# A change to a kernel

A Trainium2 kernel in raw Bass for eight cores. Each change is traced through the code before it is run; then its result is given, and at the end why.

## The inputs

From the reference program:

~~~python
kernel_name = 'mk_hybrid_d1_jaxref_1024_8b525a'
~~~

The reference program's inputs, by name, type and shape, before any split over the cores:

~~~text
L0_attn_a_x: float32 [8, 2048, 1024]
L0_attn_a_w_q: float32 [1024, 1024]
L0_attn_a_w_k: float32 [1024, 1024]
L0_attn_a_w_v: float32 [1024, 1024]
L0_attn_a_w_o: float32 [1024, 1024]
L0_attn_b_Wq: float32 [1024, 1024]
L0_attn_b_Wk: float32 [1024, 1024]
L0_attn_b_Wv: float32 [1024, 1024]
L0_attn_b_Wo: float32 [1024, 1024]
L0_ffn_router_w: float32 [16, 1024]
L0_ffn_correction_bias: float32 [16]
L0_ffn_gate_w: float32 [16, 1024, 256]
L0_ffn_up_w: float32 [16, 1024, 256]
L0_ffn_down_w: float32 [16, 256, 1024]
L0_ffn_shared_gate_w: float32 [2048, 1024]
L0_ffn_shared_up_w: float32 [2048, 1024]
L0_ffn_shared_down_w: float32 [1024, 2048]
~~~

## The kernel

This version passes the check below. Parts that the changes do not touch are left out, as marked.

~~~python
import numpy as np
import ml_dtypes
import concourse.bass as bass
import concourse.mybir as mybir
from concourse.bass_utils import run_bass_kernel_spmd
F32 = mybir.dt.float32
BF16 = mybir.dt.bfloat16
I32 = mybir.dt.int32
AF = mybir.ActivationFunctionType
ALU = mybir.AluOpType
AX = mybir.AxisListType
BF = ml_dtypes.bfloat16
S = 2048
H = 1024
NT = 16
CC = 8
NH = 16
DH = 64
QC = 512
NE = 16
WINDOW = 256
NBLK = 80
NSEQ = 4
SEQ = NBLK // NSEQ
LEAD = 44
SKIP = 4096.0
MAGIC = 12582912.0
ATTN_QK = ("aq", "ak", "bq", "bk")
ATTN_VO = ("av", "ao", "bv", "bo")
def _blocked(wt):
    c, f = wt.shape
    return np.ascontiguousarray(
        wt.reshape(c // 128, 128, f // 128, 128).transpose(2, 1, 0, 3)).reshape(f // 128, 128, c)
def host_prep(ins):
# ... lines 35 to 71 left out
        for kt, lo, hi in segs:
# ... lines 73 to 75 left out
    cf = np.zeros((128, 280), np.float32)
# ... lines 77 to 79 left out
    cf[:, 257] = -0.5
    cf[:, 258:274] = f32["L0_ffn_correction_bias"][None, :]
    cf[:, 274] = 1e-5
    d["cf"] = cf
    cb = np.zeros((128, 416), BF)
    cb[:, 0:128] = np.eye(128).astype(BF)
    cb[0:64, 128] = 1.0
# ... lines 87 to 91 left out
def group_steps(a, qc):
    if a:
        far = [("ones" if kt > 4 * qc else "full", [(kt, 0, QC)]) for kt in range(NT) if not 4 * qc <= kt < 4 * qc + 4]
        diag = [("diag", [(4 * qc + r, 0, QC)]) for r in range(4)]
        return far[:6] + diag + far[6:]
    out = []
    for j, segs in enumerate((((-2, 0, 128), (1, 128, 512)), ((-1, 0, 256), (2, 256, 512)), ((0, 0, 384), (3, 384, 512)))):
        out.append((j, [(4 * qc + kt, lo, hi) for kt, lo, hi in segs if 4 * qc + kt >= 0]))
    return out if qc else [out[2], out[0], out[1]]
def attn_steps(a):
    out = []
    for p in range(CC):
        for qc in range(4):
            g = group_steps(a, qc)
            for j, (kind, segs) in enumerate(g):
                out.append((p, qc, j, j == 0, j == len(g) - 1, kind, segs))
    return out
def attn_walk(a, ahead, steps):
    per = 64 if a else 12
    for p in range(ahead):
        for u in range(8):
            yield "mm", (p, u, 0, 8)
            for i in range(3):
                yield "rope", (p, u, i)
        if p == 0:
            for i in range(5):
                yield "chain", (p, i)
    pending = []
    total = len(steps)
    for n in range(total + 2):
# ... lines 122 to 125 left out
            yield "mask", n - 1
        if n >= 2:
            yield "values", n - 2
            for _ in range(1 if a else 2):
                if pending:
                    yield pending.pop(0)
            if steps[n - 2][4]:
                g = 4 * steps[n - 2][0] + steps[n - 2][1]
                yield "copyout", g
                pending += [("recip", (g, i)) for i in range(4)] + [("finish", g)]
        if p + ahead < CC and n < total:
            if a and k < 48:
                u, r = k // 6, k % 6
# ... lines 139 to 141 left out
                u, r = (k - 6) // 6, (k - 6) % 6
                if r % 2 == 0:
                    yield "rope", (p + 1, u, r // 2)
        if p + 1 < CC and n < total:
            if a and k >= 54 and k % 2 == 0:
                yield "chain", (p + 1, (k - 54) // 2)
            if not a and k < 5:
                yield "chain", (p + 1, k)
        if not a and p + ahead < CC and n < total:
            lo, hi = 64 * k // 12, 64 * (k + 1) // 12
            for m in range(lo, hi):
                yield "mm", (p + ahead, m // 8, m % 8, m % 8 + 1)
                if m % 8 == 7:
                    for i in range(3):
                        yield "rope", (p + ahead, m // 8, i)
    for ev in pending:
        yield ev
def build_nc():
    nc = bass.Bass("TRN2", target_bir_lowering=False)
    ap = {}
    def din(name, shape, dtype=F32):
        ap[name] = nc.dram_tensor(name, list(shape), dtype, kind="ExternalInput").ap()
# ... lines 164 to 175 left out
    yout = nc.dram_tensor("y", [S, H], F32, kind="ExternalOutput").ap()
    def scratch(name, shape, dtype):
        return nc.dram_tensor(name, list(shape), dtype, kind="Internal").ap()
# ... lines 179 to 181 left out
    wbf = scratch("wbf", (NE * 128, 6144), BF16)
    cf = nc.alloc_sbuf_tensor("cf_sb", [128, 280], F32)
    cb = nc.alloc_sbuf_tensor("cb_sb", [128, 416], BF16)
    identf, iota, pcol, neghalf = cf[:, 0:128], cf[:, 128:256], cf[:, 256:257], cf[:, 257:258]
    cbias, epsc = cf[:, 258:274], cf[:, 274:275]
    identb, sel32, maska, ltri = cb[:, 0:128], cb[:, 128:160], cb[:, 160:288], cb[:, 288:416]
    ones = nc.alloc_sbuf_tensor("ones", [128, 128], BF16)
    neg16 = nc.alloc_sbuf_tensor("neg16", [2, 128], F32)
    rw = nc.alloc_sbuf_tensor("rw_sb", [128, 128], BF16)
    w4 = nc.alloc_sbuf_tensor("w4", [128, 64], F32)
    slot_i = nc.alloc_sbuf_tensor("slot_i", [128, 64], I32)
    tok_i = nc.alloc_sbuf_tensor("tok_i", [128, NBLK], I32)
    wrow_i = nc.alloc_sbuf_tensor("wrow_i", [128, NBLK], I32)
    stats = nc.alloc_sbuf_tensor("stats", [128, 12], F32)
    mv = nc.alloc_sbuf_tensor("mv", [128, 4], F32)
    rstd = nc.alloc_sbuf_tensor("rstd", [128, 4], F32)
    nmax = nc.alloc_sbuf_tensor("nmax", [128, 2], F32)
    nred = nc.alloc_sbuf_tensor("nred", [2, 1], F32)
    bias = nc.alloc_sbuf_tensor("bias", [128, 2], F32)
    base = (nc.sbuf_base + 63) // 64 * 64
    assert base + 202 * 1024 <= nc.sbuf_top, (base, nc.sbuf_top)
    def at(name, shape, dtype, kb):
        return nc.alloc_sbuf_tensor_at(name, list(shape), dtype, offset=base + int(kb * 1024))
    XT = at("XT", (128, CC * S), BF16, 0)
    V = at("V", (128, NT * H), BF16, 32)
    WVO = at("WVO", (128, CC * H), BF16, 64)
    xt = [at(f"xt{i}", (128, H), F32, 80 + 4 * i) for i in range(3)]
    xn = [at(f"xn{i}", (128, H), BF16, 92 + 2 * i) for i in range(2)]
    AO = at("AO", (128, CC * S), BF16, 170)
    E = [at(f"E{i}", (128, 1024), BF16, 96 + 2 * i) for i in range(4)]
# ... lines 212 to 216 left out
    Q = [at(f"Q{i}", (128, S), BF16, 122 + 8 * i) for i in range(3)]
    K = [at(f"K{i}", (128, S), BF16, 126 + 8 * i) for i in range(3)]
    rp1 = at("rp1", (128, QC), F32, 146)
    rp2 = at("rp2", (128, QC), F32, 148)
    sq = at("sq", (128, 2 * S), BF16, 154)
    den = at("den", (128, QC), F32, 162)
    num = at("num", (128, QC), F32, 164)
    rcp = at("rcp", (128, QC), F32, 166)
    SL = [at(f"SL{i}", (128, 6144), BF16, 32 + 12 * i) for i in range(NSEQ)]
    XG = [at(f"XG{i}", (128, H), BF16, 80 + 2 * i) for i in range(3)]
    XGT = [at(f"XGT{i}", (128, H), BF16, 86 + 2 * i) for i in range(2)]
# ... lines 228 to 230 left out
    Y = [at(f"Y{i}", (128, H), BF16, 92 + 2 * i) for i in range(2)]
    SGU = [at(f"SGU{i}", (128, 2048), BF16, 96 + 4 * i) for i in range(2)]
    ssil = [at(f"ssil{i}", (128, QC), BF16, 104 + i) for i in range(2)]
    G = [at(f"G{i}", (128, H), BF16, 96 + 2 * i) for i in range(5)]
    G16 = [at(f"G16_{i}", (128, H), BF16, 32 + 2 * i) for i in range(16)]
    HH = at("HH", (128, NT * 2048), BF16, 106)
    SD = at("SDW", (128, 16 * H), BF16, 170)
    rt = {n: at(f"rt_{n}", (128, 256), F32, 32 + i) for i, n in enumerate(
        ("sc", "sb", "msk", "cnt", "ctm", "w", "pre", "cna", "cnb", "slot", "eq"))}
    rg = {n: at(f"rg_{n}", (128, 64), F32, 43 + 0.25 * i) for i, n in enumerate(
        ("gs", "gct", "gtm", "gm", "s1", "s2", "s3", "blk", "row", "sl4", "ta"))}
    re_ = {n: at(f"re_{n}", (128, 16), F32, 46 + 0.0625 * i) for i, n in enumerate(
        ("wsum", "nb", "ca", "cb", "tot"))}
    top8 = at("top8", (128, NT * 8), F32, 47)
    mskb = at("mskb", (128, 256), BF16, 47.5)
    ebl = at("ebl", (128, NBLK * 16), F32, 48)
    eb = at("eb", (128, NBLK), F32, 53)
    eq80 = at("eq80", (128, NBLK), F32, 53.5)
    rowhot = [at(f"rowhot{i}", (128, 512), BF16, 54 + i) for i in range(2)]
    blkeq = at("blkeq", (128, 4 * NBLK), BF16, 56)
    marks = [at(f"marks{i}", (128, 4 * 160), BF16, 57 + 1.25 * i) for i in range(2)]
    tokf = at("tokf", (128, NBLK), F32, 60)
    PP = [nc.alloc_psum_tensor(f"PP{i}", [128, 1024], F32) for i in range(4)]
    P = [PP[i // 2][:, (i % 2) * QC:(i % 2 + 1) * QC] for i in range(8)]
    PB = [PP[i // 2].bitcast(BF16)[:, (i % 2) * 1024:(i % 2 + 1) * 1024] for i in range(8)]
    def sems(*names):
        return {n: nc.alloc_semaphore(n) for n in names}
    ts = sems("const", "fill", "wvo", "rwl", "xl0", "xl1", "xl2", "xs0", "xs1", "xs2", "ad", "cm", "st", "mvs", "eps",
              "rs", "xns", "xd0", "xd1", "tr", "te", "vp", "va", "vd", "lg", "pr", "g0", "g1", "g2", "g3", "g4", *[f"g{i}" for i in range(5, 16)], "cast")
    ATT = ("w0", "w1", "cs", "u", "ra", "ue", "rb", "qk", "sqs", "cn", "cr", "ct", "cx", "cbm", "bia",
           "sc", "ex", "mk", "pv", "ev", "rc", "ao")
    FFN = ("gs0", "gs1", "sdl", "gate", "up", "si", "mu", "sig", "self", "msk", "pfx", "hot", "mark", "tok",
# ... lines 263 to 265 left out
        def __init__(self, a):
            self.a = a
            self.k = 0 if a else 1
            self.ahead = 1 if a else 2
            self.s = sems(*[("a_" if a else "b_") + n for n in ATT])
            self.s = {n[2:]: v for n, v in self.s.items()}
            self.steps = attn_steps(a)
            self.n = len(self.steps)
            self.wq, self.wk = ("aq", "ak") if a else ("bq", "bk")
            self.wo = "ao" if a else "bo"
            self.te0 = 0 if a else 32
        def walk(self):
            return attn_walk(self.a, self.ahead, self.steps)
    TA, TB = Attn(True), Attn(False)
    fs = sems(*["f_" + n for n in FFN])
    fs = {n[2:]: v for n, v in fs.items()}
    TOTAL = dict(gs0=128, gs1=128, sdl=256, gate=64, up=64, si=64, mu=64, sig=1, self=0, msk=1, pfx=1, hot=0,
                 mark=16, tok=3, xg0=27 * 16, xg1=27 * 16, xg2=26 * 16, ws0=320, ws1=320, ws2=320, ws3=320,
                 xt=80, xe=80, gu=80, sl=80, hm=80, ht=80, he=80, bd=80, ya=80, yb=80, ys0=640, ys1=640)
    def row_slot(q):
        if q < 64:
            return G[q % 5], ts[f"g{q % 5}"], 16 * (q // 5 + 1)
        k = (q - 64) % 16
        return G16[k], ts[f"g{k}"], 16 * ((q - 64) // 16 + 1 + len([m for m in range(64) if m % 5 == k]))
    def stored(n):
        return len([m for m in range(16, n + 1) if m % 3 == n % 3])
# ... lines 292 to 296 left out
        def load(t):
            n = 16 * ph + t
            k = n % 3
            if n >= 3:
                if n - 3 >= 16:
                    e.wait_ge(ts[f"xs{k}"], 16 * stored(n - 3))
                if n - 3 < 64:
                    e.wait_ge(ts["xns"], n - 2)
            if ph >= 2:
                e.wait_ge(ts[f"xs{(n - 16) % 3}"], 16 * stored(n - 16))
            src = xres[ph - 1] if ph else xres[0]
            e.dma_start(out=xt[k][:], in_=src[t * 128:(t + 1) * 128, :]).then_inc(ts[f"xl{k}"], 16)
# ... lines 309 to 324 left out
    def tensor_tiles(e, ph):
        if ph == 0:
            e.wait_ge(ts["const"], 32)
        if ph in (1, 3):
            T = (TA, TB)[ph // 2]
# ... lines 330 to 429 left out
    def scalar_tiles(e, ph):
        for t in range(NT + 4):
            n = 16 * ph + t
            if ph in (0, 2) and t >= 4:
                vt = 16 * (ph // 2) + t - 4
                e.wait_ge(ts["vp"], 2 * vt + 1)
                e.copy(V[:, (t - 4) * H:(t - 4) * H + QC], P[6]).then_inc(ts["va"], 1)
            if 2 <= t < NT + 2:
                m = n - 2
                e.wait_ge(ts["tr"], m + 1)
                dst = XT[:].rearrange("p (c s) -> p c s", c=CC)[:, :, (t - 2) * 128:(t - 1) * 128]
                e.copy(dst, PB[4].rearrange("p (c s) -> p c s", c=CC)).then_inc(ts["te"], 1)
    def gpsimd_rstd(e, n):
        e.wait_ge(ts["mvs"], n + 1)
        if n >= 2:
            e.wait_ge(ts["xns"], n - 1)
        r = rstd[:, n % 2:n % 2 + 1]
        e.tensor_tensor(r, mv[:, 2 * (n % 2) + 1:2 * (n % 2) + 2], epsc, ALU.add).then_inc(ts["eps"], 1)
        e.wait_ge(ts["eps"], n + 1)
        e.tensor_tensor(r, r, neghalf, ALU.pow).then_inc(ts["rs"], 1)
    def tensor_attn(e, T):
# ... lines 451 to 453 left out
        def fill(bank, sem, count):
            e.wait_ge(*read_by[bank])
            read_by[bank] = (sem, count)
        for ev, d in T.walk():
            if ev == "mm":
# ... lines 459 to 462 left out
                if lo == 0:
                    e.wait_ge(ts["te"], T.te0 + 4 * qc + 4)
                    if u == 0:
                        e.wait_ge(s[f"w{p % 2}"], 32 * (p // 2 + 1))
# ... lines 467 to 474 left out
                    mm.then_inc(s["u"], 1)
            elif ev == "chain":
                p, i = d
                if i == 0:
                    e.wait_ge(s["sqs"], 8 * p + 8)
                    if p == 0:
                        e.wait_ge(ts["const"], 32)
                        e.wait_ge(ts["fill"], 2)
                    for z in range(2):
                        fill(6 + z, s["cr"], 2 * p + z + 1)
                        for j in range(4):
                            mm = e.matmul(P[6 + z][32 * j:32 * j + 32, :], sel32,
                                          sq[:, z * S + j * QC:z * S + j * QC + QC],
                                          start=True, stop=True, tile_position=(0, 32 * j))
                        mm.then_inc(s["cn"], 1)
                elif i == 2:
                    e.wait_ge(s["cr"], 2 * p + 2)
                    fill(6, s["cx"], p + 1)
                    e.transpose(P[6][0:2, 0:128], nmax[:], identf).then_inc(s["ct"], 1)
                elif i == 4:
                    e.wait_ge(s["cx"], p + 1)
                    fill(7, s["bia"], p + 1)
                    e.matmul(P[7][:, 0:1], neg16[:], nred[:], start=True, stop=True).then_inc(s["cbm"], 1)
            elif ev == "scores":
                n = d
                p, qc, j, first, last, kind, segs = T.steps[n]
                b = 2 * (n % 2)
                if first and qc == 0:
                    e.wait_ge(s["qk"] if a else s["ue"], 8 * (p + 1))
                if n >= 2:
                    e.wait_ge(s["ex"], n - 1)
# ... lines 506 to 557 left out
    def scalar_attn(e, T):
        s, a = T.s, T.a
        for ev, d in T.walk():
            if ev == "scores":
                n = d
                p, qc, j, first, last, kind, segs = T.steps[n]
                if first and qc == 0:
                    e.wait_ge(s["bia"], p + 1)
                e.wait_ge(s["sc"], n + 1)
                if n >= 4:
                    e.wait_ge(s["pv"], n - 3)
                lo = segs[0][1]
                e.activation(E[n % 4][:].rearrange("p (h q) -> p h q", h=2)[:, :, lo:QC],
                             PP[n % 2][:].rearrange("p (h q) -> p h q", h=2)[:, :, lo:QC], AF.Exp,
                             bias=bias[:, p % 2:p % 2 + 1], scale=0.125).then_inc(s["ex"], 1)
            elif ev == "rope" and not a and d[2] == 0:
                p, u, i = d
                n = 8 * p + u
                e.wait_ge(s["u"], n + 1)
                dst = (Q, K)[u % 2][p % 3][:, (u // 2) * QC:(u // 2 + 1) * QC]
                e.copy(dst, P[6 + n % 2]).then_inc(s["ue"], 1)
            elif ev == "copyout" and not a:
                g = d
                e.wait_ge(s["pv"], 12 * (g // 4) + 3 * (g % 4) + 3)
                if g:
                    e.wait_ge(s["ao"], g)
                e.copy(den[:], P[5]).then_inc(s["ev"], 1)
                e.copy(num[:], P[4]).then_inc(s["ev"], 1)
    def vector_attn(e, T):
        s, a = T.s, T.a
        masks = 0
        cut = []
        e.wait_ge(s["cs"], 32 if a else 16)
        for ev, d in T.walk():
            if ev == "rope":
# ... lines 593 to 597 left out
                if i == 0 and a:
                    e.wait_ge(s["u"], n + 1)
                    if n:
                        e.wait_ge(s["qk"], n)
                    e.tensor_mul(rp1[:], pb, csc[:, qc * QC:(qc + 1) * QC]).then_inc(s["ra"], 1)
                    e.stream_shuffle(rp2[:], pb, [(z + 16) % 32 for z in range(32)]).then_inc(s["ue"], 1)
                elif i == 1 and a:
                    e.wait_ge(s["ue"], n + 1)
                    e.tensor_mul(rp2[:], rp2[:], css[:, qc * QC:(qc + 1) * QC]).then_inc(s["rb"], 1)
                    e.wait_ge(s["ra"], n + 1)
                    e.wait_ge(s["rb"], n + 1)
                    e.tensor_add(dst, rp1[:], rp2[:]).then_inc(s["qk"], 1)
                elif i == 2:
                    if a:
                        e.wait_ge(s["qk"], n + 1)
                    else:
                        e.wait_ge(s["ue"], n + 1)
                    if u == 0 and p:
                        e.wait_ge(s["cn"], 2 * p)
                    e.tensor_mul(sq[:, (u % 2) * S + qc * QC:(u % 2) * S + (qc + 1) * QC], dst, dst).then_inc(s["sqs"], 1)
            elif ev == "chain":
                p, i = d
                if i == 1:
                    for z in range(2):
                        e.wait_ge(s["cn"], 2 * p + z + 1)
                        if p:
                            e.wait_ge(s["ct"], p)
                        e.tensor_reduce(nmax[:, z:z + 1], P[6 + z], AX.X, ALU.max).then_inc(s["cr"], 1)
                elif i == 3:
                    e.wait_ge(s["ct"], p + 1)
                    e.tensor_reduce(nred[:], P[6][0:2, 0:128], AX.X, ALU.max).then_inc(s["cx"], 1)
                elif i == 4:
                    e.wait_ge(s["cbm"], p + 1)
                    if p >= 2:
                        e.wait_ge(s["ex"], (64 if a else 12) * (p - 1))
                    e.tensor_copy(bias[:, p % 2:p % 2 + 1], P[7][:, 0:1]).then_inc(s["bia"], 1)
            elif ev == "mask":
                n = d
                p, qc, j, first, last, kind, segs = T.steps[n]
# ... lines 637 to 655 left out
            elif ev == "copyout" and a:
                g = d
                e.wait_ge(s["pv"], 16 * (g + 1))
                if g:
                    e.wait_ge(s["ao"], g)
                e.tensor_copy(den[:], P[5]).then_inc(s["ev"], 1)
                e.tensor_copy(num[:], P[4]).then_inc(s["ev"], 1)
            elif ev == "recip":
                g, i = d
                e.wait_ge(s["ev"], 2 * g + 2)
                if g:
                    e.wait_ge(s["ao"], g)
                e.reciprocal(rcp[:, i * 128:i * 128 + 128], den[:, i * 128:i * 128 + 128]).then_inc(s["rc"], 1)
            elif ev == "finish":
                g = d
                e.wait_ge(s["rc"], 4 * g + 4)
                o = AO[:, (g // 4) * S + (g % 4) * QC:(g // 4) * S + (g % 4 + 1) * QC]
                e.tensor_mul(o, num[:], rcp[:]).then_inc(s["ao"], 1)
    def tensor_ffn(e, f):
        s = fs
        o = {n: f * v for n, v in TOTAL.items()}
        T = (TA, TB)[f]
        ph = 2 * f + 1
        def unit(U, lo, hi):
            hc, qc = U // 4, U % 4
            b = 2 * (U % 2) if U < LEAD else 0
            before = U - 1 if U < LEAD + 1 else U
            if lo == 0:
                e.wait_ge(s[f"gs{hc % 2}"], o["gs0"] + 16 * (hc // 2 + 1))
                e.wait_ge(ts["te"], 16 * ph + 4 * qc + 4)
                if U < 2:
                    e.wait_ge(ts["ad"], 16 * ph)
                else:
                    e.wait_ge(s["si"], o["si"] + before)
            if lo <= 8 < hi and U >= 2:
                e.wait_ge(s["mu"], o["mu"] + before)
            for m in range(lo, hi):
                cc = m % 8
                mm = e.matmul(P[b + m // 8], SGU[hc % 2][:, m * 128:m * 128 + 128],
                              XT[:, cc * S + qc * QC:cc * S + qc * QC + QC], start=(cc == 0), stop=(cc == 7))
                if m == 7:
                    mm.then_inc(s["gate"], 1)
                if m == 15:
                    mm.then_inc(s["up"], 1)
        def prefix():
            e.wait_ge(s["msk"], o["msk"] + 1)
            e.wait_ge(T.s["bia"], 8)
            e.wait_ge(T.s["ue"], 64)
            e.matmul(P[6][:, 0:256], ltri, mskb[:], start=True, stop=True)
            e.matmul(P[7][:, 0:256], ones[:], mskb[:], start=True, stop=True).then_inc(s["pfx"], 1)
        def mark(t):
            if t == 0:
                e.wait_ge(ts["te"], 16 * ph + 16)
            e.wait_ge(s["hot"], 48 * f + 3 * t + 3)
            for k in range(4):
                mm = e.matmul(P[4][:, 0:160], rowhot[t % 2][:, k * 128:k * 128 + 128],
                              marks[t % 2][:, k * 160:k * 160 + 160],
                              start=(t == 0 and k == 0), stop=(t == 15 and k == 3))
            mm.then_inc(s["mark"], 1)
        def turn(i):
            e.wait_ge(s[f"xg{i % 3}"], o[f"xg{i % 3}"] + 16 * (i // 3 + 1))
            if i:
                e.wait_ge(s["xe"], o["xe"] + i)
            for cc in range(CC):
                mm = e.transpose(PB[2][:, cc * 128:cc * 128 + 128], XG[i % 3][:, cc * 128:cc * 128 + 128], identb)
            mm.then_inc(s["xt"], 1)
        def gate_up(i):
            e.wait_ge(s["xe"], o["xe"] + i + 1)
            e.wait_ge(s[f"ws{i % 4}"], o["ws0"] + 16 * (i // 4 + 1))
            if i >= 2:
                e.wait_ge(s["hm"], o["hm"] + i - 1)
                e.wait_ge(s["sl"], o["sl"] + i - 1)
            for cc in range(CC):
                mm = e.matmul(P[4 + i % 2], XGT[i % 2][:, cc * 128:cc * 128 + 128], SL[i % 4][:, cc * 512:cc * 512 + 512],
                              start=(cc == 0), stop=(cc == 7))
            mm.then_inc(s["gu"], 1)
# ... lines 732 to 739 left out
        e.wait_ge(s["mu"], o["mu"] + LEAD)
        e.wait_ge(s["tok"], o["tok"] + 3)
        turn(0)
        gate_up(0)
        for i in range(NBLK):
            if i + 1 < NBLK:
                turn(i + 1)
            unit(LEAD + i // 4, 4 * (i % 4), 4 * (i % 4) + 4)
            e.wait_ge(s["hm"], o["hm"] + i + 1)
            if i:
                e.wait_ge(s["he"], o["he"] + i)
            for j in range(2):
# ... lines 752 to 765 left out
    def scalar_ffn(e, f):
        s = fs
        o = {n: f * v for n, v in TOTAL.items()}
        def silu(U):
            b = 2 * (U % 2) if U < LEAD else 0
            e.wait_ge(s["gate"], o["gate"] + U + 1)
            if U >= 2:
                e.wait_ge(s["mu"], o["mu"] + U - 1)
            e.activation(ssil[U % 2][:], P[b], AF.Silu).then_inc(s["si"], 1)
        def turned(i):
            e.wait_ge(s["xt"], o["xt"] + i + 1)
            if i >= 2:
                e.wait_ge(s["gu"], o["gu"] + i - 1)
            e.copy(XGT[i % 2][:], PB[2]).then_inc(s["xe"], 1)
        def gate(i):
            e.wait_ge(s["gu"], o["gu"] + i + 1)
            if i >= 2:
                e.wait_ge(s["hm"], o["hm"] + i - 1)
            e.activation(sil[i % 2][:], P[4 + i % 2][:, 0:256], AF.Silu).then_inc(s["sl"], 1)
        e.wait_ge(ts["lg"], 16 * (f + 1))
        e.activation(rt["sc"][:], P[5][:, 0:256], AF.Sigmoid).then_inc(s["sig"], 1)
        for U in range(LEAD):
            silu(U)
        turned(0)
        gate(0)
        for i in range(NBLK):
            if i + 1 < NBLK:
                turned(i + 1)
            if i % 4 == 2:
                silu(LEAD + i // 4)
            if i + 1 < NBLK:
                gate(i + 1)
            e.wait_ge(s["bd"], o["bd"] + i + 1)
            if i >= 2:
                e.wait_ge(s[f"ys{i % 2}"], o["ys0"] + 16 * (i // 2))
            e.copy(Y[i % 2][:, 0:QC], P[6]).then_inc(s["ya"], 1)
    own = [0]
    def vector_route(e, f):
        s = fs
        o = {n: f * v for n, v in TOTAL.items()}
        def step(inst):
            inst.then_inc(s["self"], 1)
            own[0] += 1
            e.wait_ge(s["self"], own[0])
        sc, sb, msk, cnt, ctm = (rt[n][:] for n in ("sc", "sb", "msk", "cnt", "ctm"))
        def te(a):
            return a.rearrange("p (t e) -> p t e", e=16)
        e.wait_ge(s["sig"], o["sig"] + 1)
# ... lines 814 to 818 left out
        g4, s1, s2, s3, gm, gc, gt = (
            rg[n][:].rearrange("p (t g) -> p t g", g=4) for n in ("gs", "s1", "s2", "s3", "gm", "gct", "gtm"))
# ... lines 821 to 850 left out
        step(e.tensor_single_scalar(rg["gm"][:], rg["gct"][:], 2.0, ALU.is_lt))
# ... lines 852 to 884 left out
        pre, ca, cb_, slot, eq = (rt[n][:] for n in ("pre", "cna", "cnb", "slot", "eq"))
# ... lines 886 to 924 left out
        for t in range(NT):
            step(e.max(out=top8[:, 8 * t:8 * t + 8], in_=slot[:, 16 * t:16 * t + 16]))
            yield
        sl4, blk, row, ta = rg["sl4"][:], rg["blk"][:], rg["row"][:], rg["ta"][:]
        step(e.tensor_copy(sl4.rearrange("p (t k) -> p t k", k=4),
                           top8[:].rearrange("p (t k) -> p t k", k=8)[:, :, 0:4]))
        yield
# ... lines 932 to 938 left out
        yield
        e.tensor_copy(slot_i[:], sl4).then_inc(s["tok"], 1)
        yield
        step(e.tensor_tensor(ebl[:].rearrange("p (b e) -> p b e", e=16),
                             iota[:, 0:NBLK].rearrange("p (b e) -> p b e", e=1).broadcast_to((128, NBLK, 16)),
                             ba.rearrange("p (b e) -> p b e", b=1).broadcast_to((128, NBLK, 16)), ALU.is_ge))
        yield
# ... lines 946 to 957 left out
        yield
        e.tensor_copy(wrow_i[:], eb[:]).then_inc(s["tok"], 1)
        yield
        for t in range(NT):
# ... lines 962 to 971 left out
            e.tensor_tensor(rowhot[t % 2][:].rearrange("p (k r) -> p k r", k=4),
                            iota.rearrange("p (k r) -> p k r", k=1).broadcast_to((128, 4, 128)),
                            r4.broadcast_to((128, 4, 128)), ALU.is_equal).then_inc(s["hot"], 1)
            e.tensor_scalar_mul(m3[:, :, 0:NBLK], q4, pcol).then_inc(s["hot"], 1)
            e.tensor_scalar_mul(m3[:, :, NBLK:160], q4, float(t)).then_inc(s["hot"], 1)
            yield
            if t == 0:
                sl3, w3 = (a.rearrange("p (t k) -> p t k", k=4) for a in (sl4, w4[:]))
                for k in range(4):
                    step(e.tensor_tensor(te(eq), te(slot), sl3[:, :, k:k + 1].broadcast_to((128, 16, 16)), ALU.is_equal))
                    yield
                    step(e.tensor_mul(eq, eq, w))
                    yield
                    step(e.tensor_reduce(w3[:, :, k], te(eq), AX.X, ALU.add))
                    yield
        e.wait_ge(s["mark"], o["mark"] + 16)
        step(e.tensor_copy(tokf[:], P[4][:, 0:NBLK]))
        yield
        step(e.scalar_tensor_tensor(tokf[:], P[4][:, NBLK:160], 128.0, tokf[:], ALU.mult, ALU.add))
        yield
        e.tensor_copy(tok_i[:], tokf[:]).then_inc(s["tok"], 1)
    def vector_ffn(e, f):
        s = fs
        o = {n: f * v for n, v in TOTAL.items()}
        def mul(U):
            hc, qc = U // 4, U % 4
            b = (2 * (U % 2) if U < LEAD else 0) + 1
            e.wait_ge(s["si"], o["si"] + U + 1)
            e.wait_ge(s["up"], o["up"] + U + 1)
            e.tensor_tensor(HH[:].rearrange("p (t h c) -> p t h c", t=16, h=16)[:, 4 * qc:4 * qc + 4, hc, :],
                            ssil[U % 2][:].rearrange("p (t c) -> p t c", t=4),
                            P[b].rearrange("p (t c) -> p t c", t=4), ALU.mult).then_inc(s["mu"], 1)
        def hidden(i):
            e.wait_ge(s["sl"], o["sl"] + i + 1)
            if i:
                e.wait_ge(s["ht"], o["ht"] + i)
            e.tensor_mul(hb[:], sil[i % 2][:], P[4 + i % 2][:, 256:512]).then_inc(s["hm"], 1)
# ... lines 1009 to 1013 left out
        for _ in route:
# ... lines 1015 to 1030 left out
    def sync_ffn(e, f):
        s = fs
        o = {n: f * v for n, v in TOTAL.items()}
        for i in range(NBLK):
            b = (i % NSEQ) * SEQ + i // NSEQ
            e.wait_ge(s["ya"], o["ya"] + i + 1)
            e.wait_ge(s["yb"], o["yb"] + i + 1)
            e.dma_start(out=yd[f][b * 128:(b + 1) * 128, :], in_=Y[i % 2][:]).then_inc(s[f"ys{i % 2}"], 16)
    def gpsimd_sgu(e, f, hc):
        if hc >= 2:
            e.wait_ge(fs["up"], 64 * f + 4 * (hc - 1))
        else:
            T = (TA, TB)[f]
            e.wait_ge(T.s["pv"], T.n)
        e.dma_start(out=SGU[hc % 2][:], in_=ap["sgu"][hc]).then_inc(fs[f"gs{hc % 2}"], 16)
    def gpsimd_ffn(e, f, last_row):
        s = fs
        o = {n: f * v for n, v in TOTAL.items()}
        ph = 2 * f + 1
        e.wait_ge(ts["pr"], 16 * ph)
        for hc in range(16):
            e.dma_start(out=SD[:, hc * H:hc * H + H], in_=ap["sd"][hc]).then_inc(s["sdl"], 16)
        for hc in range(2, 12):
            gpsimd_sgu(e, f, hc)
        e.wait_ge(ts["cast"], 16 * 48)
        for k in range(3):
            n = max(m for m in range(16 * ph, 16 * ph + 16) if m % 3 == k)
            e.wait_ge(ts[f"xs{k}"], 16 * stored(n))
        for k in range(2):
            e.wait_ge(ts[f"xd{k}"], 128 * (f + 1))
        e.wait_ge(s["tok"], o["tok"] + 3)
        for i in range(NBLK):
            b = (i % NSEQ) * SEQ + i // NSEQ
            if i >= 3:
                e.wait_ge(s["xt"], o["xt"] + i - 2)
            e.indirect_dma_start(out=XG[i % 3][:], out_offset=None, in_=xnd[f],
                                 in_offset=bass.IndirectOffsetOnAxis(ap=tok_i[:, b:b + 1], axis=0)).then_inc(s[f"xg{i % 3}"], 16)
            if i >= 4:
                e.wait_ge(s["bd"], o["bd"] + i - 3)
            e.indirect_dma_start(out=SL[i % 4][:], out_offset=None, in_=wbf,
                                 in_offset=bass.IndirectOffsetOnAxis(ap=wrow_i[:, b:b + 1], axis=0),
                                 bounds_check=last_row, oob_is_err=False).then_inc(s[f"ws{i % 4}"], 16)
            if i in (4, 20, 36, 52):
                gpsimd_sgu(e, f, 12 + i // 16)
    def gpsimd_sums(e, f):
        ph = 2 * f + 2
        e.wait_ge(fs["up"], 64 * (f + 1))
        e.wait_ge(fs["mu"], 64 * (f + 1))
        e.wait_ge(fs["ys0"], 640 * (f + 1))
        e.wait_ge(fs["ys1"], 640 * (f + 1))
        for t in range(NT + 1):
            if t < NT:
                for k in range(4):
                    q = 64 * f + 4 * t + k
                    rows, sem, count = row_slot(q)
                    ring = 16 if f else 5
                    if q >= 64 * f + ring:
                        e.wait_ge(ts["cm"], q - ring + 1)
                    e.indirect_dma_start(out=rows[:], out_offset=None, in_=yd[f],
                                         in_offset=bass.IndirectOffsetOnAxis(ap=slot_i[:, 4 * t + k:4 * t + k + 1], axis=0)).then_inc(sem, 16)
            if t and ph < 4:
                gpsimd_rstd(e, 16 * ph + t - 1)
            if ph == 2 and t == 3:
                gpsimd_pair(e, TB, 0)
                gpsimd_pair(e, TB, 1)
    def gpsimd_vo(e, name):
        for cc in range(CC):
            e.dma_start(out=WVO[:, cc * H:cc * H + H], in_=ap[name][cc]).then_inc(ts["wvo"], 16)
    def gpsimd_pair(e, T, p):
        if p >= 2:
            e.wait_ge(T.s["u"], 8 * (p - 1))
        elif not T.a:
            e.wait_ge(ts["pr"], 18)
        for z, n in enumerate((T.wq, T.wk)):
            e.dma_start(out=wqk[p % 2][:, z * 1024:z * 1024 + 1024], in_=ap[n][p]).then_inc(T.s[f"w{p % 2}"], 16)
    with nc.Block() as block:
        @block.tensor
        def _(e):
            tensor_tiles(e, 0)
            tensor_attn(e, TA)
            tensor_tiles(e, 1)
            tensor_ffn(e, 0)
            tensor_tiles(e, 2)
            tensor_attn(e, TB)
            tensor_tiles(e, 3)
            tensor_ffn(e, 1)
            tensor_tiles(e, 4)
        @block.vector
        def _(e):
            e.memset(ones[:], 1.0).then_inc(ts["fill"], 1)
            e.memset(neg16[:], -1.0 / 16).then_inc(ts["fill"], 1)
            vector_tiles(e, 0)
            vector_attn(e, TA)
            vector_tiles(e, 1)
            vector_ffn(e, 0)
            vector_tiles(e, 2)
            vector_attn(e, TB)
            vector_tiles(e, 3)
            vector_ffn(e, 1)
            vector_tiles(e, 4)
        @block.scalar
        def _(e):
            scalar_tiles(e, 0)
            scalar_attn(e, TA)
            scalar_tiles(e, 1)
            scalar_ffn(e, 0)
            scalar_tiles(e, 2)
            scalar_attn(e, TB)
            scalar_tiles(e, 3)
            scalar_ffn(e, 1)
        @block.gpsimd
        def _(e):
# ... lines 1143 to 1154 left out
            for p in range(CC):
                if p + 2 < CC:
                    gpsimd_pair(e, TA, p + 2)
                for i in range(6):
# ... lines 1159 to 1161 left out
                    e.dma_start(out=wbf[r0:r0 + 128, c0:c0 + 2048],
                                in_=ap["wexp"][r0:r0 + 128, c0:c0 + 2048]).then_inc(ts["cast"], 16)
            gpsimd_sgu(e, 0, 0)
            gpsimd_sgu(e, 0, 1)
# ... lines 1166 to 1170 left out
            gpsimd_sums(e, 0)
            e.wait_ge(ts["vp"], 64)
            gpsimd_vo(e, "bo")
            for p in range(2, CC):
                gpsimd_pair(e, TB, p)
            gpsimd_sgu(e, 1, 0)
            gpsimd_sgu(e, 1, 1)
            for n in range(48, 64):
# ... lines 1179 to 1183 left out
        def _(e):
            e.dma_start(out=cf[:], in_=ap["cf"]).then_inc(ts["const"], 16)
            e.dma_start(out=cb[:], in_=ap["cb"]).then_inc(ts["const"], 16)
            sync_tiles(e, 0)
            e.dma_start(out=csc[:], in_=ap["csc"]).then_inc(TA.s["cs"], 16)
            e.dma_start(out=css[:], in_=ap["css"]).then_inc(TA.s["cs"], 16)
            sync_tiles(e, 1)
            sync_ffn(e, 0)
# ... lines 1192 to 1201 left out
def kernel(**inputs):
    return _run(inputs)
# ... lines 1204 to 1217 left out
~~~

## The check

Each version is built for the chip and then run in the instruction-level simulator with its race detector on. The run must end, and the outputs must be finite and agree with the reference within bounds. A version can fail by a data race, a semaphore race, a deadlock, NaN or inf, wrong values, a read of memory that it has not written, or a refusal by the build. The simulator fills memory that was never written with NaN and refuses most reads of bytes that still belong to an earlier tile.

## Change 1, to the kernel above

~~~diff
--- before.py
+++ after.py
@@ -80,6 +80,7 @@
     cf[:, 257] = -0.5
     cf[:, 258:274] = f32["L0_ffn_correction_bias"][None, :]
     cf[:, 274] = 1e-5
+    cf[:, 275] = -1.0
     d["cf"] = cf
     cb = np.zeros((128, 416), BF)
     cb[:, 0:128] = np.eye(128).astype(BF)
@@ -110,11 +111,14 @@
     per = 64 if a else 12
     for p in range(ahead):
         for u in range(8):
-            yield "mm", (p, u, 0, 8)
+            yield "mm", (p, u, 0, 4)
+            if p and u < 4:
+                yield "chain", (p - 1, u)
+            yield "mm", (p, u, 4, 8)
             for i in range(3):
                 yield "rope", (p, u, i)
-        if p == 0:
-            for i in range(5):
+        if ahead == 1:
+            for i in range(4):
                 yield "chain", (p, i)
     pending = []
     total = len(steps)
@@ -126,13 +130,12 @@
             yield "mask", n - 1
         if n >= 2:
             yield "values", n - 2
-            for _ in range(1 if a else 2):
-                if pending:
-                    yield pending.pop(0)
+            if pending and (a or steps[n - 2][4]):
+                yield pending.pop(0)
             if steps[n - 2][4]:
                 g = 4 * steps[n - 2][0] + steps[n - 2][1]
                 yield "copyout", g
-                pending += [("recip", (g, i)) for i in range(4)] + [("finish", g)]
+                pending += ([("recip", (g, i)) for i in range(4)] if a else []) + [("finish", g)]
         if p + ahead < CC and n < total:
             if a and k < 48:
                 u, r = k // 6, k % 6
@@ -142,18 +145,19 @@
                 u, r = (k - 6) // 6, (k - 6) % 6
                 if r % 2 == 0:
                     yield "rope", (p + 1, u, r // 2)
-        if p + 1 < CC and n < total:
-            if a and k >= 54 and k % 2 == 0:
-                yield "chain", (p + 1, (k - 54) // 2)
-            if not a and k < 5:
-                yield "chain", (p + 1, k)
-        if not a and p + ahead < CC and n < total:
-            lo, hi = 64 * k // 12, 64 * (k + 1) // 12
-            for m in range(lo, hi):
-                yield "mm", (p + ahead, m // 8, m % 8, m % 8 + 1)
-                if m % 8 == 7:
-                    for i in range(3):
-                        yield "rope", (p + ahead, m // 8, i)
+        if a and p + 1 < CC and n < total and k >= 54 and k % 2 == 0 and k < 62:
+            yield "chain", (p + 1, (k - 54) // 2)
+        if not a and n < total:
+            if p + ahead < CC:
+                for m in range(64 * k // 12, 64 * (k + 1) // 12):
+                    if m % 8 == 4 and m < 32:
+                        yield "chain", (p + 1, m // 8)
+                    yield "mm", (p + ahead, m // 8, m % 8, m % 8 + 1)
+                    if m % 8 == 7:
+                        for i in range(3):
+                            yield "rope", (p + ahead, m // 8, i)
+            elif p + 1 < CC and k % 2 == 0 and k < 8:
+                yield "chain", (p + 1, k // 2)
     for ev in pending:
         yield ev
 def build_nc():
@@ -183,7 +187,7 @@
     cf = nc.alloc_sbuf_tensor("cf_sb", [128, 280], F32)
     cb = nc.alloc_sbuf_tensor("cb_sb", [128, 416], BF16)
     identf, iota, pcol, neghalf = cf[:, 0:128], cf[:, 128:256], cf[:, 256:257], cf[:, 257:258]
-    cbias, epsc = cf[:, 258:274], cf[:, 274:275]
+    cbias, epsc, minus1 = cf[:, 258:274], cf[:, 274:275], cf[:, 275:276]
     identb, sel32, maska, ltri = cb[:, 0:128], cb[:, 128:160], cb[:, 160:288], cb[:, 288:416]
     ones = nc.alloc_sbuf_tensor("ones", [128, 128], BF16)
     neg16 = nc.alloc_sbuf_tensor("neg16", [2, 128], F32)
@@ -238,7 +242,7 @@
     rt = {n: at(f"rt_{n}", (128, 256), F32, 32 + i) for i, n in enumerate(
         ("sc", "sb", "msk", "cnt", "ctm", "w", "pre", "cna", "cnb", "slot", "eq"))}
     rg = {n: at(f"rg_{n}", (128, 64), F32, 43 + 0.25 * i) for i, n in enumerate(
-        ("gs", "gct", "gtm", "gm", "s1", "s2", "s3", "blk", "row", "sl4", "ta"))}
+        ("gs", "gct", "gtm", "gm", "s1", "s2", "s3", "sl4"))}
     re_ = {n: at(f"re_{n}", (128, 16), F32, 46 + 0.0625 * i) for i, n in enumerate(
         ("wsum", "nb", "ca", "cb", "tot"))}
     top8 = at("top8", (128, NT * 8), F32, 47)
@@ -246,10 +250,11 @@
     ebl = at("ebl", (128, NBLK * 16), F32, 48)
     eb = at("eb", (128, NBLK), F32, 53)
     eq80 = at("eq80", (128, NBLK), F32, 53.5)
-    rowhot = [at(f"rowhot{i}", (128, 512), BF16, 54 + i) for i in range(2)]
-    blkeq = at("blkeq", (128, 4 * NBLK), BF16, 56)
-    marks = [at(f"marks{i}", (128, 4 * 160), BF16, 57 + 1.25 * i) for i in range(2)]
-    tokf = at("tokf", (128, NBLK), F32, 60)
+    rowhot = [at(f"rowhot{i}", (128, 512), BF16, 69 + i) for i in range(2)]
+    blkeq = at("blkeq", (128, 4 * NBLK), BF16, 71)
+    marks = [at(f"marks{i}", (128, 4 * 160), BF16, 72 + 1.25 * i) for i in range(2)]
+    tokf = at("tokf", (128, NBLK), F32, 75)
+    rg["blk"], rg["row"] = (at(f"rg_{n}", (128, 64), F32, kb) for n, kb in (("blk", 76), ("row", 76.25)))
     PP = [nc.alloc_psum_tensor(f"PP{i}", [128, 1024], F32) for i in range(4)]
     P = [PP[i // 2][:, (i % 2) * QC:(i % 2 + 1) * QC] for i in range(8)]
     PB = [PP[i // 2].bitcast(BF16)[:, (i % 2) * 1024:(i % 2 + 1) * 1024] for i in range(8)]
@@ -475,26 +480,25 @@
                     mm.then_inc(s["u"], 1)
             elif ev == "chain":
                 p, i = d
-                if i == 0:
+                bank = 6 + (i + (not a)) % 2
+                if i < 2:
                     e.wait_ge(s["sqs"], 8 * p + 8)
                     if p == 0:
                         e.wait_ge(ts["const"], 32)
                         e.wait_ge(ts["fill"], 2)
-                    for z in range(2):
-                        fill(6 + z, s["cr"], 2 * p + z + 1)
-                        for j in range(4):
-                            mm = e.matmul(P[6 + z][32 * j:32 * j + 32, :], sel32,
-                                          sq[:, z * S + j * QC:z * S + j * QC + QC],
-                                          start=True, stop=True, tile_position=(0, 32 * j))
-                        mm.then_inc(s["cn"], 1)
+                    fill(bank, s["cr"], 2 * p + i + 1)
+                    for j in range(4):
+                        mm = e.matmul(P[bank][32 * j:32 * j + 32, :], sel32, sq[:, i * S + j * QC:i * S + j * QC + QC],
+                                      start=True, stop=True, tile_position=(0, 32 * j))
+                    mm.then_inc(s["cn"], 1)
                 elif i == 2:
                     e.wait_ge(s["cr"], 2 * p + 2)
-                    fill(6, s["cx"], p + 1)
-                    e.transpose(P[6][0:2, 0:128], nmax[:], identf).then_inc(s["ct"], 1)
-                elif i == 4:
+                    fill(bank, s["cx"], p + 1)
+                    e.transpose(P[bank][0:2, 0:128], nmax[:], identf).then_inc(s["ct"], 1)
+                else:
                     e.wait_ge(s["cx"], p + 1)
-                    fill(7, s["bia"], p + 1)
-                    e.matmul(P[7][:, 0:1], neg16[:], nred[:], start=True, stop=True).then_inc(s["cbm"], 1)
+                    fill(bank, s["bia"], p + 1)
+                    e.matmul(P[bank][:, 0:1], neg16[:], nred[:], start=True, stop=True).then_inc(s["cbm"], 1)
             elif ev == "scores":
                 n = d
                 p, qc, j, first, last, kind, segs = T.steps[n]
@@ -570,12 +574,6 @@
                 e.activation(E[n % 4][:].rearrange("p (h q) -> p h q", h=2)[:, :, lo:QC],
                              PP[n % 2][:].rearrange("p (h q) -> p h q", h=2)[:, :, lo:QC], AF.Exp,
                              bias=bias[:, p % 2:p % 2 + 1], scale=0.125).then_inc(s["ex"], 1)
-            elif ev == "rope" and not a and d[2] == 0:
-                p, u, i = d
-                n = 8 * p + u
-                e.wait_ge(s["u"], n + 1)
-                dst = (Q, K)[u % 2][p % 3][:, (u // 2) * QC:(u // 2 + 1) * QC]
-                e.copy(dst, P[6 + n % 2]).then_inc(s["ue"], 1)
             elif ev == "copyout" and not a:
                 g = d
                 e.wait_ge(s["pv"], 12 * (g // 4) + 3 * (g % 4) + 3)
@@ -601,6 +599,9 @@
                         e.wait_ge(s["qk"], n)
                     e.tensor_mul(rp1[:], pb, csc[:, qc * QC:(qc + 1) * QC]).then_inc(s["ra"], 1)
                     e.stream_shuffle(rp2[:], pb, [(z + 16) % 32 for z in range(32)]).then_inc(s["ue"], 1)
+                elif i == 0:
+                    e.wait_ge(s["u"], n + 1)
+                    e.tensor_copy(dst, pb).then_inc(s["ue"], 1)
                 elif i == 1 and a:
                     e.wait_ge(s["ue"], n + 1)
                     e.tensor_mul(rp2[:], rp2[:], css[:, qc * QC:(qc + 1) * QC]).then_inc(s["rb"], 1)
@@ -612,25 +613,27 @@
                         e.wait_ge(s["qk"], n + 1)
                     else:
                         e.wait_ge(s["ue"], n + 1)
-                    if u == 0 and p:
-                        e.wait_ge(s["cn"], 2 * p)
+                    if u < 2 and p:
+                        e.wait_ge(s["cn"], 2 * p - 1 + u)
                     e.tensor_mul(sq[:, (u % 2) * S + qc * QC:(u % 2) * S + (qc + 1) * QC], dst, dst).then_inc(s["sqs"], 1)
             elif ev == "chain":
                 p, i = d
-                if i == 1:
-                    for z in range(2):
-                        e.wait_ge(s["cn"], 2 * p + z + 1)
-                        if p:
-                            e.wait_ge(s["ct"], p)
-                        e.tensor_reduce(nmax[:, z:z + 1], P[6 + z], AX.X, ALU.max).then_inc(s["cr"], 1)
-                elif i == 3:
+                pb = P[6 + (i + (not a)) % 2]
+                if i < 2:
+                    e.wait_ge(s["cn"], 2 * p + i + 1)
+                    if p:
+                        e.wait_ge(s["ct"], p)
+                    e.tensor_reduce(nmax[:, i:i + 1], pb, AX.X, ALU.max).then_inc(s["cr"], 1)
+                elif i == 2:
                     e.wait_ge(s["ct"], p + 1)
-                    e.tensor_reduce(nred[:], P[6][0:2, 0:128], AX.X, ALU.max).then_inc(s["cx"], 1)
-                elif i == 4:
+                    if p:
+                        e.wait_ge(s["cbm"], p)
+                    e.tensor_reduce(nred[:], pb[0:2, 0:128], AX.X, ALU.max).then_inc(s["cx"], 1)
+                else:
                     e.wait_ge(s["cbm"], p + 1)
                     if p >= 2:
                         e.wait_ge(s["ex"], (64 if a else 12) * (p - 1))
-                    e.tensor_copy(bias[:, p % 2:p % 2 + 1], P[7][:, 0:1]).then_inc(s["bia"], 1)
+                    e.tensor_copy(bias[:, p % 2:p % 2 + 1], pb[:, 0:1]).then_inc(s["bia"], 1)
             elif ev == "mask":
                 n = d
                 p, qc, j, first, last, kind, segs = T.steps[n]
@@ -668,7 +671,9 @@
                 e.reciprocal(rcp[:, i * 128:i * 128 + 128], den[:, i * 128:i * 128 + 128]).then_inc(s["rc"], 1)
             elif ev == "finish":
                 g = d
-                e.wait_ge(s["rc"], 4 * g + 4)
+                e.wait_ge(s["rc"], 4 * g + 4 if a else g + 1)
+                if not a:
+                    e.wait_ge(s["ev"], 2 * g + 2)
                 o = AO[:, (g // 4) * S + (g % 4) * QC:(g // 4) * S + (g % 4 + 1) * QC]
                 e.tensor_mul(o, num[:], rcp[:]).then_inc(s["ao"], 1)
     def tensor_ffn(e, f):
@@ -740,11 +745,12 @@
         e.wait_ge(s["mu"], o["mu"] + LEAD)
         e.wait_ge(s["tok"], o["tok"] + 3)
         turn(0)
+        turn(1)
         gate_up(0)
         for i in range(NBLK):
-            if i + 1 < NBLK:
-                turn(i + 1)
             unit(LEAD + i // 4, 4 * (i % 4), 4 * (i % 4) + 4)
+            if i + 2 < NBLK:
+                turn(i + 2)
             e.wait_ge(s["hm"], o["hm"] + i + 1)
             if i:
                 e.wait_ge(s["he"], o["he"] + i)
@@ -787,10 +793,11 @@
         for U in range(LEAD):
             silu(U)
         turned(0)
+        turned(1)
         gate(0)
         for i in range(NBLK):
-            if i + 1 < NBLK:
-                turned(i + 1)
+            if i + 2 < NBLK:
+                turned(i + 2)
             if i % 4 == 2:
                 silu(LEAD + i // 4)
             if i + 1 < NBLK:
@@ -925,7 +932,7 @@
         for t in range(NT):
             step(e.max(out=top8[:, 8 * t:8 * t + 8], in_=slot[:, 16 * t:16 * t + 16]))
             yield
-        sl4, blk, row, ta = rg["sl4"][:], rg["blk"][:], rg["row"][:], rg["ta"][:]
+        sl4, blk, row = rg["sl4"][:], rg["blk"][:], rg["row"][:]
         step(e.tensor_copy(sl4.rearrange("p (t k) -> p t k", k=4),
                            top8[:].rearrange("p (t k) -> p t k", k=8)[:, :, 0:4]))
         yield
@@ -939,6 +946,14 @@
         yield
         e.tensor_copy(slot_i[:], sl4).then_inc(s["tok"], 1)
         yield
+        sl3, w3 = (a.rearrange("p (t k) -> p t k", k=4) for a in (sl4, w4[:]))
+        for k in range(4):
+            step(e.tensor_tensor(te(eq), te(slot), sl3[:, :, k:k + 1].broadcast_to((128, 16, 16)), ALU.is_equal))
+            yield
+            step(e.tensor_mul(eq, eq, w))
+            yield
+            step(e.tensor_reduce(w3[:, :, k], te(eq), AX.X, ALU.add))
+            yield
         step(e.tensor_tensor(ebl[:].rearrange("p (b e) -> p b e", e=16),
                              iota[:, 0:NBLK].rearrange("p (b e) -> p b e", e=1).broadcast_to((128, NBLK, 16)),
                              ba.rearrange("p (b e) -> p b e", b=1).broadcast_to((128, NBLK, 16)), ALU.is_ge))
@@ -975,15 +990,6 @@
             e.tensor_scalar_mul(m3[:, :, 0:NBLK], q4, pcol).then_inc(s["hot"], 1)
             e.tensor_scalar_mul(m3[:, :, NBLK:160], q4, float(t)).then_inc(s["hot"], 1)
             yield
-            if t == 0:
-                sl3, w3 = (a.rearrange("p (t k) -> p t k", k=4) for a in (sl4, w4[:]))
-                for k in range(4):
-                    step(e.tensor_tensor(te(eq), te(slot), sl3[:, :, k:k + 1].broadcast_to((128, 16, 16)), ALU.is_equal))
-                    yield
-                    step(e.tensor_mul(eq, eq, w))
-                    yield
-                    step(e.tensor_reduce(w3[:, :, k], te(eq), AX.X, ALU.add))
-                    yield
         e.wait_ge(s["mark"], o["mark"] + 16)
         step(e.tensor_copy(tokf[:], P[4][:, 0:NBLK]))
         yield
@@ -1048,11 +1054,21 @@
         o = {n: f * v for n, v in TOTAL.items()}
         ph = 2 * f + 1
         e.wait_ge(ts["pr"], 16 * ph)
-        for hc in range(16):
-            e.dma_start(out=SD[:, hc * H:hc * H + H], in_=ap["sd"][hc]).then_inc(s["sdl"], 16)
+        def block_weights(i):
+            b = (i % NSEQ) * SEQ + i // NSEQ
+            e.indirect_dma_start(out=SL[i % 4][:], out_offset=None, in_=wbf,
+                                 in_offset=bass.IndirectOffsetOnAxis(ap=wrow_i[:, b:b + 1], axis=0),
+                                 bounds_check=last_row, oob_is_err=False).then_inc(s[f"ws{i % 4}"], 16)
         for hc in range(2, 12):
             gpsimd_sgu(e, f, hc)
-        e.wait_ge(ts["cast"], 16 * 48)
+            if hc < 10:
+                for z in (2 * hc - 4, 2 * hc - 3):
+                    e.dma_start(out=SD[:, z * H:z * H + H], in_=ap["sd"][z]).then_inc(s["sdl"], 16)
+            if hc == 9:
+                e.wait_ge(ts["cast"], 16 * 48)
+                e.wait_ge(s["tok"], o["tok"] + 2)
+                for i in range(3):
+                    block_weights(i)
         for k in range(3):
             n = max(m for m in range(16 * ph, 16 * ph + 16) if m % 3 == k)
             e.wait_ge(ts[f"xs{k}"], 16 * stored(n))
@@ -1067,9 +1083,8 @@
                                  in_offset=bass.IndirectOffsetOnAxis(ap=tok_i[:, b:b + 1], axis=0)).then_inc(s[f"xg{i % 3}"], 16)
             if i >= 4:
                 e.wait_ge(s["bd"], o["bd"] + i - 3)
-            e.indirect_dma_start(out=SL[i % 4][:], out_offset=None, in_=wbf,
-                                 in_offset=bass.IndirectOffsetOnAxis(ap=wrow_i[:, b:b + 1], axis=0),
-                                 bounds_check=last_row, oob_is_err=False).then_inc(s[f"ws{i % 4}"], 16)
+            if i >= 3:
+                block_weights(i)
             if i in (4, 20, 36, 52):
                 gpsimd_sgu(e, f, 12 + i // 16)
     def gpsimd_sums(e, f):
@@ -1171,8 +1186,15 @@
             gpsimd_sums(e, 0)
             e.wait_ge(ts["vp"], 64)
             gpsimd_vo(e, "bo")
-            for p in range(2, CC):
-                gpsimd_pair(e, TB, p)
+            gpsimd_pair(e, TB, 2)
+            gpsimd_pair(e, TB, 3)
+            for g in range(32):
+                e.wait_ge(TB.s["ev"], 2 * g + 1)
+                if g:
+                    e.wait_ge(TB.s["ao"], g)
+                e.tensor_tensor(rcp[:], den[:], minus1.broadcast_to((128, QC)), ALU.pow).then_inc(TB.s["rc"], 1)
+                if g % 4 == 3 and g // 4 + 4 < CC:
+                    gpsimd_pair(e, TB, g // 4 + 4)
             gpsimd_sgu(e, 1, 0)
             gpsimd_sgu(e, 1, 1)
             for n in range(48, 64):
~~~

### Trace

1. Hunks in order.
- host_prep: cf column 275 = -1.0.
- attn_walk: prelude `mm` split into (0,4) and (4,8). Chains become four events, moved between the halves for TB. TB `recip` events dropped.
- Names: `minus1`; `ta` removed; `rowhot`, `blkeq`, `marks`, `tokf`, `blk`, `row` moved to 69–76.5 KB.
- tensor_attn and vector_attn chain: bank `6 + (i + (not a)) % 2`.
- TB rope copy from ScalarE to VectorE (`ue`).
- TB reciprocal to GpSimd (`rc`).
- tensor_ffn and scalar_ffn: turn lookahead two (PB[2], XGT).
- vector_route: `w4` computation moved before `ebl`.
- gpsimd_ffn: SD loads spread, SL0–2 prefetched after `tok` + 2.
- Main GpSimd body: 32 pow steps, TB pairs interleaved.

2. Could the constant be missing or out of range? `cf` is [128, 280], so column 275 fits and is loaded with the same DMA as `epsc`. GpSimd has already passed `vp` ≥ 64 by then, and the PE waited `const` 32 before any of that. The operand is written in time.

3. Does a chain matmul break an open `mm` group? For TB, unit u of pair p uses bank 6+u%2 (8p is even; the removed ScalarE copy read `P[6 + n % 2]`). chain i runs inside unit u=i, bank 6+(i+1)%2. i=0: mm in 6, chain in 7. i=1: 7 and 6. i=2: 6 and 7. i=3: 7 and 6. Always the other bank; the Trainium skill's PSUM page says `first_mm` clears only its own bank, so the half-finished sum survives.

4. Is the other bank free? `fill` waits the bank's recorded reader. Pair 1, chain(0,0): bank 7 last held unit (0,7), read by the VectorE copy. Then unit (1,1) fills bank 7 after `cr` 1; chain(0,1) fills 6 after unit (1,0)'s copy; unit (1,2) waits `cr` 2; chain(0,2) takes 7; unit (1,3) waits `cx` 1; chain(0,3) takes 6; unit (1,4) waits `bia` 1. The mm-side fill line is left out, but TB already split units one matmul at a time. VectorE uses `pb` with the same bank formula.

5. Can this order lock up? VectorE's walk has chain(0,u) before rope(1,u), matching PE, which issues the chain before the second half that increments `u`. Each wait refers to an earlier event of the same walk. The middle: pair p≥2 in steady state has m=4, 12, 20, 28, thus chain 0–3 at k=0, 2, 3, 5. Last: p=6 yields chain(7,0..3) at k=0, 2, 4, 6. For TA k=54, 56, 58, 60 give i=0–3. All eight pairs get four chains, so `bia` reaches 8 for prefix.

6. Is `sq` overwritten early? rope(p,0) writes half 0 after `cn` ≥ 2p-1, rope(p,1) writes half 1 after `cn` ≥ 2p. For p=1 these are 1 and 2, exactly chain(0,0) and chain(0,1). `sqs` ≥ 8p+8 for chain 1 may already read 9, yet half 1 is complete and protected. `nmax` is guarded by `ct` ≥ p, `nred` by `cbm` ≥ p, and `bias` by `ex` ≥ 12(p-1). Closed.

7. VectorE copy: `e.wait_ge(s["u"], n + 1)`, then `tensor_copy(dst, pb)`, then `ue`. The square waits `ue` n+1, which covers the same-engine read-after-write. The old Q/K slot's PE readers precede the mm in PE order, exactly what `u` publishes. `ue` still totals 64. `dst` and `pb` are set in partly omitted lines, but both serve neighbouring branches.

8. TB reciprocal. Copyout g raises `ev` to 2g+1 (den), 2g+2 (num). GpSimd waits 2g+1 and `ao` g, writes `rcp`, and increments `rc` to g+1. finish(g) waits `rc` g+1 and `ev` 2g+2. den for g+1 waits `ao` g+1, which followed the GpSimd read. All operands are in SBUF, which GpSimd may reach, and pow is the ALU op already used in `gpsimd_rstd`. Is finish(g-1) placed before copyout(g)? The pop comes first in the same iteration, then copyout; finish(31) drains in the final loop. No cycle.

9. TB weights: pairs 2, 3 wait `u` 8, 16. At g=3 pair 4 waits `u` 24, reached at n=11, while copyout 3 is at n=13. Pair 4 is needed from n=24. At g=15 pair 7 is issued at about n=49 and needed from n=60. GpSimd never waits on work that needs its own later `rc`.

10. Turn lookahead. PE: turn(0), turn(1) waits `xe` 1; ScalarE: turned(0), turned(1), gate(0). Loop i=0: turn(2) waits `xe` 2, given by turned(1). turned(2) waits `gu` 1, so XGT[0] is free. At i=77, turn(79) waits `xe` 79 from turned(78) in ScalarE's loop 76. XG has three slots, and gather i waits `xt` i-2; SL i+1 waits only `bd` i-2. SGU 13 at GpSimd i=20 needs `up` 48, reached at PE i=15. Counts stay 80.

11. SL prefetch. SL0–2 occupy 32–68 KB. Live route buffers after `tok` + 2 must lie elsewhere: rowhot 69–71, blkeq 71–71.625, marks 72–74.5, tokf 75–75.3125, blk 76, row 76.25. `slot`, `eq`, `w` and `sl4` were last read by the moved `w4` steps, each waited through `self`, before the second `tok`. `eb` is read by the instruction that makes that increment. SL3 (68–80) is first written at i=3, after `tok` + 3. These addresses overlap WVO (64–80), but the route starts after `sig`, which follows all 16 `lg`, after the last projection. Lines 932–938 and 962–971 are left out; any use of `ta` or a 32–68 KB scratch there cannot be judged.

12. Does `tok` + 2 at hc=9 starve the PE? SGU 10 comes after it and is needed by unit 40. VectorE must finish wrow_i using at most the products of units 0–39. The interleave of route with mul (1009–1013) and of mark with units (732–739) is left out, so no cycle is shown; the twelve `w4` yields moved ahead of `tok` 2 tighten it. SD loads: hc 2–9 give z 0–15, `sdl` 256, with `pr` already waited.

13. Weighing: no printed line yields a fault. The riskiest new access is the SL0–2 gather over route scratch, closed by `e.wait_ge(s["tok"], o["tok"] + 2)` together with the moved buffers. The remaining doubt is a deadlock if the unseen route pacing reaches `tok` 2 after unit 40. The forecast is a pass.

Verdict before the run: it passes the check (chance of passing: 77 in 100).

### Result

The version passed the check. It also gave the right result on a Trainium2 chip.

## Why change 1 passed

A near version deadlocked:

~~~text
DeadlockException: Deadlock detected!
simulate(): machine quiescent with 5 timeline(s) still parked — deadlock:
  Core 0: PE waits for DVE, DVE waits for PE.
  Core 0: PE is stuck at I-11310 (EventSemaphore, just before kernel.py:472): b_cr (Sem175) is 2 and must be >= 3. DVE I-22262 (TensorReduce, kernel.py:624) would add 1, but comes 9 instructions after I-22253, where DVE is stuck; 13 more instructions would add to it.
  Core 0: DVE is stuck at I-22253 (EventSemaphore, just before kernel.py:602): b_u (Sem168) is 16 and must be >= 17. PE I-11320 (Matmult, kernel.py:472) would add 1, but comes 10 instructions after I-11310, where PE is stuck; 47 more instructions would add to it.
[cut]
~~~

From that version to this one (the hunks that bear on the fault; 6 others are left out):

~~~diff
--- before.py
+++ after.py
@@ -142,16 +146,17 @@
                 if r % 2 == 0:
                     yield "rope", (p + 1, u, r // 2)
-        if p + 1 < CC and n < total:
-            if a and k >= 54 and k % 2 == 0:
-                yield "chain", (p + 1, (k - 54) // 2)
-            if not a and k % 2 == 0 and k < 10:
+        if a and p + 1 < CC and n < total and k >= 54 and k % 2 == 0 and k < 62:
+            yield "chain", (p + 1, (k - 54) // 2)
+        if not a and n < total:
+            if p + ahead < CC:
+                for m in range(64 * k // 12, 64 * (k + 1) // 12):
+                    if m % 8 == 4 and m < 32:
+                        yield "chain", (p + 1, m // 8)
+                    yield "mm", (p + ahead, m // 8, m % 8, m % 8 + 1)
+                    if m % 8 == 7:
+                        for i in range(3):
+                            yield "rope", (p + ahead, m // 8, i)
+            elif p + 1 < CC and k % 2 == 0 and k < 8:
                 yield "chain", (p + 1, k // 2)
-        if not a and p + ahead < CC and n < total:
-            lo, hi = 64 * k // 12, 64 * (k + 1) // 12
-            for m in range(lo, hi):
-                yield "mm", (p + ahead, m // 8, m % 8, m % 8 + 1)
-                if m % 8 == 7:
-                    for i in range(3):
-                        yield "rope", (p + ahead, m // 8, i)
     for ev in pending:
         yield ev
@@ -476,24 +481,23 @@
             elif ev == "chain":
                 p, i = d
-                if i == 0:
+                bank = 6 + (i + (not a)) % 2
+                if i < 2:
                     e.wait_ge(s["sqs"], 8 * p + 8)
                     if p == 0:
                         e.wait_ge(ts["const"], 32)
                         e.wait_ge(ts["fill"], 2)
-                    for z in range(2):
-                        fill(6 + z, s["cr"], 2 * p + z + 1)
-                        for j in range(4):
-                            mm = e.matmul(P[6 + z][32 * j:32 * j + 32, :], sel32,
-                                          sq[:, z * S + j * QC:z * S + j * QC + QC],
-                                          start=True, stop=True, tile_position=(0, 32 * j))
-                        mm.then_inc(s["cn"], 1)
+                    fill(bank, s["cr"], 2 * p + i + 1)
+                    for j in range(4):
+                        mm = e.matmul(P[bank][32 * j:32 * j + 32, :], sel32, sq[:, i * S + j * QC:i * S + j * QC + QC],
+                                      start=True, stop=True, tile_position=(0, 32 * j))
+                    mm.then_inc(s["cn"], 1)
                 elif i == 2:
                     e.wait_ge(s["cr"], 2 * p + 2)
-                    fill(6, s["cx"], p + 1)
-                    e.transpose(P[6][0:2, 0:128], nmax[:], identf).then_inc(s["ct"], 1)
-                elif i == 4:
+                    fill(bank, s["cx"], p + 1)
+                    e.transpose(P[bank][0:2, 0:128], nmax[:], identf).then_inc(s["ct"], 1)
+                else:
                     e.wait_ge(s["cx"], p + 1)
-                    fill(7, s["bia"], p + 1)
-                    e.matmul(P[7][:, 0:1], neg16[:], nred[:], start=True, stop=True).then_inc(s["cbm"], 1)
+                    fill(bank, s["bia"], p + 1)
+                    e.matmul(P[bank][:, 0:1], neg16[:], nred[:], start=True, stop=True).then_inc(s["cbm"], 1)
             elif ev == "scores":
                 n = d
@@ -612,23 +614,25 @@
                     else:
                         e.wait_ge(s["ue"], n + 1)
-                    if u == 0 and p:
-                        e.wait_ge(s["cn"], 2 * p)
+                    if u < 2 and p:
+                        e.wait_ge(s["cn"], 2 * p - 1 + u)
                     e.tensor_mul(sq[:, (u % 2) * S + qc * QC:(u % 2) * S + (qc + 1) * QC], dst, dst).then_inc(s["sqs"], 1)
             elif ev == "chain":
                 p, i = d
-                if i == 1:
-                    for z in range(2):
-                        e.wait_ge(s["cn"], 2 * p + z + 1)
-                        if p:
-                            e.wait_ge(s["ct"], p)
-                        e.tensor_reduce(nmax[:, z:z + 1], P[6 + z], AX.X, ALU.max).then_inc(s["cr"], 1)
-                elif i == 3:
+                pb = P[6 + (i + (not a)) % 2]
+                if i < 2:
+                    e.wait_ge(s["cn"], 2 * p + i + 1)
+                    if p:
+                        e.wait_ge(s["ct"], p)
+                    e.tensor_reduce(nmax[:, i:i + 1], pb, AX.X, ALU.max).then_inc(s["cr"], 1)
+                elif i == 2:
                     e.wait_ge(s["ct"], p + 1)
-                    e.tensor_reduce(nred[:], P[6][0:2, 0:128], AX.X, ALU.max).then_inc(s["cx"], 1)
-                elif i == 4:
+                    if p:
+                        e.wait_ge(s["cbm"], p)
+                    e.tensor_reduce(nred[:], pb[0:2, 0:128], AX.X, ALU.max).then_inc(s["cx"], 1)
+                else:
                     e.wait_ge(s["cbm"], p + 1)
                     if p >= 2:
                         e.wait_ge(s["ex"], (64 if a else 12) * (p - 1))
-                    e.tensor_copy(bias[:, p % 2:p % 2 + 1], P[7][:, 0:1]).then_inc(s["bia"], 1)
+                    e.tensor_copy(bias[:, p % 2:p % 2 + 1], pb[:, 0:1]).then_inc(s["bia"], 1)
             elif ev == "mask":
                 n = d
~~~

The near version broke in the order in which PE and VectorE meet the TB `chain` events.

In the near version, `chain` (1,0) filled banks 6 and 7 at k=0 and recorded `cr` 3 and 4 as their readers. Unit (2,0) refills bank 6, so PE parks on `b_cr` 3, as the message shows. VectorE raises `cr` 3 only in `chain` (1,1), which `k % 2 == 0 and k < 10` puts at k=2. At k=1, m=7 yields `rope` (2,0,0), where VectorE waits for `b_u` 17, which needs that same unit. The message names both waits. In the kernel before the change, `k < 5` put `chain` (1,1) at k=1, ahead of that `rope`.

The passing version has one fill and one VectorE read per event, in one bank. `if m % 8 == 4 and m < 32:` puts `chain` (1,0) at m=4, before m=7. `bank = 6 + (i + (not a)) % 2` gives bank 7 while unit (2,0) is in 6, so its half sum stands. Unit (2,1) then waits for `cr` 3, whose reduce VectorE meets before `rope` (2,0,0). The rule comes from the code: each engine executes its waits in walk order.

The trace in hindsight. The forecast was right. Step 5 decided it, with steps 3 and 4: "VectorE's walk has chain(0,u) before rope(1,u)" is the kind of order that the near version lacked one pair later, where `chain` (1,1) came after `rope` (2,0,0). Recounted and holding: the banks of step 3; `chain` at k=0, 2, 3, 5; `cn` 1 and 2 in step 6; `u` 24 at n=11 and pair 7 near n=49 in step 9; `up` 48 at i=15; SL0–2 at 32–68 KB; `sdl` 256. Step 13 ranks the SL0–2 gather as riskiest, whereas the near run broke in the chain order. Steps 11 and 12 left open hidden uses of `ta` or scratch and the route pacing before unit 40, on left-out lines; the pass settles both for the run made.

To carry over. When two engines follow one event list and a fill waits for a bank's recorded reader, check that the reading engine meets that read before any wait on the refilled bank's result. Recheck this whenever events are respaced or split.
